# A change to a kernel

A Trainium2 kernel in raw Bass. Each change is traced through the code before it is run; then its result is given, and at the end why.

## The inputs

From the reference program:

~~~python
kernel_name = 'mk_decoder_postln_d1_seqx_r4_87f8f8'
~~~

The reference program's inputs, by name, type and shape:

~~~text
x: float32 [4, 512, 512]
ctx_1024: float32 [4, 512, 256]
L0_attn_q_weight: float32 [512, 512]
L0_attn_k_weight: float32 [512, 512]
L0_attn_v_weight: float32 [512, 512]
L0_attn_o_weight: float32 [512, 512]
L0_attn_q_bias: float32 [512]
L0_attn_k_bias: float32 [512]
L0_attn_v_bias: float32 [512]
L0_attn_o_bias: float32 [512]
L0_xattn_Wq: float32 [128, 256]
L0_xattn_bq: float32 [128]
L0_xattn_Wk: float32 [128, 256]
L0_xattn_bk: float32 [128]
L0_ffn_w_gate: float32 [2048, 512]
L0_ffn_w_up: float32 [2048, 512]
L0_ffn_w_down: float32 [512, 2048]
~~~

## The kernel

This version passes the check below. Parts that the changes do not touch are left out, as marked.

~~~python
from contextlib import ExitStack
import concourse.bass as bass
from concourse import mybir
F32 = mybir.dt.float32
BF16 = mybir.dt.bfloat16
ALU = mybir.AluOpType
ACT = mybir.ActivationFunctionType
AX = mybir.AxisListType
P = 128
NB, S, D = 4, 512, 512
T = NB * S
KD = D // P
# ... lines 13 to 24 left out
FF = 2048
FK = FF // P
MAGIC = 1.5 * 2.0 ** 23
# ... lines 28 to 30 left out
HRING, YRING, LAG1 = 6, 4, 4
# ... lines 32 to 35 left out
def decoder_layer(nc, io):
    whole = ExitStack()
    with whole:
# ... lines 39 to 59 left out
        pv_z3 = keep("pv_z3", [P, 2, S])
# ... lines 61 to 104 left out
        def need(eng, name, n):
            if n > 0:
                eng.wait_ge(E(name), n)
        def did(ins, name):
            ins.then_inc(E(name), 1)
# ... lines 110 to 125 left out
        class Decompose:
# ... lines 127 to 144 left out
            def wide(self, t, k):
                return t[:, k, :].unsqueeze(2).to_broadcast([P, NC, CHUNK])
# ... lines 147 to 149 left out
            def center(self, dve):
                link(dve, dve.tensor_tensor(self.bias[:], self.hi[:], self.lo[:], ALU.add))
# ... lines 152 to 158 left out
            def levels(self, dve):
# ... lines 160 to 163 left out
                dve.tensor_copy(self.top_bc[:], self.top[:].to_broadcast([NC, P])).then_inc(top_ready, 1)
# ... lines 165 to 176 left out
                tmax = self.tmax[:].unsqueeze(1).to_broadcast([P, KD, NC])
                go(dve.memset(self.frac[:], 2.0 ** (1 - LEVELS)))
                for j in range(LEVELS - 1):
                    go(dve.scalar_tensor_tensor(out=self.cond[:], in0=self.cmax[:], scalar=2.0 ** (LEVELS - 1 - j),
                                                in1=tmax, op0=ALU.mult, op1=ALU.is_gt))
                    go(dve.scalar_tensor_tensor(out=self.frac[:], in0=self.cond[:], scalar=2.0 ** (j + 1 - LEVELS),
                                                in1=self.frac[:], op0=ALU.mult, op1=ALU.add))
                go(dve.tensor_tensor(self.frac[:], self.frac[:],
                                     self.traw[:].unsqueeze(1).to_broadcast([P, KD, NC]), ALU.mult))
                go(dve.tensor_scalar(self.frac[:], self.frac[:], TINY, None, ALU.max))
                dve.reciprocal(self.cmax[:], self.frac[:])
                go(dve.tensor_tensor(self.frac[:], self.frac[:],
                                     self.rtb_all[:].unsqueeze(1).to_broadcast([P, KD, NC]), ALU.mult))
# ... lines 190 to 196 left out
            def finish(self, dve, i):
                k = self.ORDER[i]
                dve.wait_ge(rounded, i + 1)
                link(dve, dve.scalar_tensor_tensor(
                    out=n_T[:, k].rearrange("p b (c t) -> p (b c) t", t=CHUNK), in0=self.tile(k), scalar=-MAGIC,
                    in1=self.wide(self.frac, k), op0=ALU.add, op1=ALU.mult))
# ... lines 203 to 217 left out
        with stage:
# ... lines 219 to 313 left out
            def act_turn(act, B):
                need(act, f"turned_out{B % 2}", 16 * (B // 2))
                for n in range(KD):
                    need(act, "attn_T_mm", 4 * B + n + 1)
                    did(act.copy(e_turned[:, B % 2, n, :], TURN_BANK[n % 2]), "attn_T_sb")
# ... lines 319 to 339 left out
            def act_spread(act, i):
# ... lines 341 to 343 left out
                if i == 3:
                    act.copy(sbc[:, 1], s_col["o"][:].to_broadcast([P, KD, P]))
                act.copy(sbc[:, 0], rs[:, i, :].unsqueeze(2).to_broadcast([P, KD, P])).then_inc(bc_ready, 1)
# ... lines 347 to 355 left out
            def act_split_high(act, i):
                act.wait_ge(bias_step, 7 * i + 2)
                act.copy(split_of(i)[0:NC, :], b_tmp[:, 0, :]).then_inc(bias_step, 1)
            def act_split_middle(act, i):
                act.wait_ge(bias_step, 7 * i + 4)
                act.copy(b_bf[:], b_tmp[:, 1, :])
                act.copy(split_of(i)[NC:2 * NC, :], b_tmp[:, 1, :]).then_inc(bias_step, 1)
            def act_split_low(act, i):
                act.wait_ge(bias_step, 7 * i + 6)
                act.copy(split_of(i)[2 * NC:3 * NC, :], b_lo[:]).then_inc(bias_step, 1)
# ... lines 366 to 370 left out
            with nc.Block() as block:
                @block.sync
                def _(sp):
# ... lines 374 to 405 left out
                    for i, v in enumerate("qkv"):
                        sp.dma_start(b_rows[:, i, :], io[v + "b"].unsqueeze(0)).then_inc(rows_in, 16)
# ... lines 408 to 433 left out
                def _(act):
# ... lines 435 to 440 left out
                    act.copy(identb[:], identf[:]).then_inc(act_set, 1)
# ... lines 442 to 488 left out
                    act.copy(chunk_of[:].rearrange("p b t -> p (b t)"), chunk_stage)
                    act.wait_ge(w_used, 4)
                    act.copy(so_row[:], E_BANK[0])
                    act.copy(rso_row[:], ROW_BANK[0:NC, :])
                @block.gpsimd
                def _(pool):
# ... lines 495 to 498 left out
                    pool.memset(magic[:], MAGIC).then_inc(pool_set, 1)
# ... lines 500 to 527 left out
                def _(dve):
# ... lines 529 to 538 left out
                    def weight_round(i):
                        raw = xT[:, 0]
                        dve.wait_ge(rows_T, i + 1)
                        link(dve, dve.tensor_tensor(raw, wT_raw[:, i % 3], ROW_BANK.unsqueeze(1).to_broadcast([P, KD, D]), ALU.mult))
                        dve.tensor_scalar(w_int[WEIGHTS[i]][:].rearrange("p k c m -> p k (c m)"), raw, MAGIC, -MAGIC,
                                          ALU.add, ALU.add).then_inc(w_used, 1)
# ... lines 545 to 575 left out
                    dve.tensor_reduce(f_sum[:], f_abs[:], AX.X, ALU.add).then_inc(f_total, 1)
# ... lines 577 to 581 left out
        def chunk_wide(t, ct):
            return t[:, ct, :].unsqueeze(2).to_broadcast([P, CB, CHUNK])
# ... lines 584 to 592 left out
        def sp_spread(sp, m, rs_bc):
# ... lines 594 to 598 left out
            if b >= 2:
                need(sp, "n_done", 4 * (b - 1))
            sp.dma_start(rs_bc, rs_dram[m].unsqueeze(1).to_broadcast([HEADS // KD, HD, S])).then_inc(E("spread_in"), 16)
# ... lines 602 to 616 left out
        def dve_bias(dve, b, step):
            own = c_bias[:, :, CB * b:CB * b + CB]
            if step == 0:
                link(dve, dve.tensor_tensor(own, c_hi[:], c_lo[:], ALU.add))
# ... lines 621 to 636 left out
        def dve_top(dve, b, bank):
# ... lines 638 to 641 left out
            dve.tensor_copy(row, c_top[:].to_broadcast([CB, P])).then_inc(top_ready, 1)
# ... lines 643 to 650 left out
        def dve_levels(dve, b, step):
            def by_level(t):
                return t.rearrange("p l (k c) -> p l k c", k=KD)
            def each(ap, shape):
                return ap.to_broadcast(shape)
# ... lines 656 to 665 left out
            if step == 3:
                link(dve, dve.tensor_tensor(c_level[:], c_cmax[:].rearrange("p k c -> p (k c)").unsqueeze(1).to_broadcast([P, LEVELS - 1, KD * CB]),
                                            levels[:, 0].to_broadcast([P, LEVELS - 1, KD * CB]), ALU.mult))
            if step == 4:
                for k in range(KD):
                    last = dve.tensor_tensor(c_level[:, :, CB * k:CB * k + CB], c_level[:, :, CB * k:CB * k + CB],
                                             c_tmax[:].unsqueeze(1).to_broadcast([P, LEVELS - 1, CB]), ALU.is_gt)
                link(dve, last)
            if step == 5:
                link(dve, dve.tensor_tensor(c_level[:], c_level[:], levels[:, 1].to_broadcast([P, LEVELS - 1, KD * CB]), ALU.mult))
            if step == 6:
                link(dve, dve.tensor_reduce(c_frac[:].rearrange("p k c -> p (k c)"), c_level[:].rearrange("p l c -> p c l"),
                                            AX.X, ALU.add))
            if step == 7:
                link(dve, dve.scalar_tensor_tensor(out=c_frac[:], in0=c_frac[:], scalar=2.0 ** (1 - LEVELS),
                                                   in1=c_traw[:].unsqueeze(1).to_broadcast([P, KD, CB]), op0=ALU.add,
# ... lines 682 to 687 left out
            if step == 10:
                link(dve, dve.tensor_tensor(c_frac[:], c_frac[:], c_rtb[:].unsqueeze(1).to_broadcast([P, KD, CB]), ALU.mult))
        def pool_center(pool, b, ct):
            pool.wait_ge(bias_ready, b + 2)
            tile = chunked(ctx_T[:, b % 2, ct, :])
            wide = c_bias[:, ct, CB * b:CB * b + CB].unsqueeze(2).to_broadcast([P, CB, CHUNK])
# ... lines 694 to 703 left out
        def dve_n(dve, b, ct):
            need(dve, "rounded_c", 4 * b + ct + 1)
            did(dve.scalar_tensor_tensor(out=chunked(n_T[:, ct, b, :]), in0=chunked(ctx_T[:, b % 2, ct, :]),
                                         scalar=-MAGIC, in1=chunk_wide(c_frac, ct), op0=ALU.add, op1=ALU.mult), "n_done")
# ... lines 708 to 723 left out
        def dve_bias_o(dve, i, step, bank, bo_row, tmp, tmp_bf):
            o = bias_o[:].rearrange("p k m -> p (k m)")
            if step == 0:
                need(dve, "bo_mm", i + 1)
                need(dve, "wo_in", 32 * (i + 1))
                did(dve.tensor_tensor(tmp[:, 0, :], bank[0:NC, :], bo_row, ALU.add), "bo_read")
# ... lines 730 to 743 left out
        def load_wo(eng, woT, bo_row):
            eng.dma_start(woT, io["oT"].rearrange("(k p) o -> p k o", p=P)).then_inc(E("wo_in"), 16)
            eng.dma_start(bo_row, io["ob"].unsqueeze(0).to_broadcast([NC, D])).then_inc(E("wo_in"), 16)
        stage = ExitStack()
        with stage:
# ... lines 749 to 938 left out
            def act_high(act, t, c):
# ... lines 940 to 942 left out
                act.copy(parts[:, c, 0, :], y[:, c, :]).then_inc(hi_ready, 1)
            def act_middle(act, t, c):
                act.wait_ge(r1_ready, 2 * t.m + c + 1)
                act.copy(parts[:, c, 1, :], rest[:]).then_inc(mid_ready, 1)
# ... lines 947 to 981 left out
            def dve_y(dve, t, c):
# ... lines 983 to 985 left out
                dve.scalar_tensor_tensor(
# ... lines 987 to 989 left out
                    in1=tb_all[:, t.b, :].unsqueeze(2).to_broadcast([P, CB, CHUNK]),
# ... lines 991 to 1071 left out
            def sp_parts(sp, t):
                for c, pieces in enumerate((((0, 3, True), (1, 2, True), (2, 1, False)),
# ... lines 1074 to 1076 left out
                    for part, many, again in pieces:
                        src = parts[:, c, part:part + (1 if again else many), :]
                        if again:
                            src = src.to_broadcast([P, many, S])
# ... lines 1081 to 1123 left out
            def pool_ffn(pool, c):
                raw = f_ring[:, c % 2, :]
                need(pool, "f_round", c + 1)
                did(pool.tensor_scalar(raw, raw, MAGIC - 1.0, MAGIC + 1.0, ALU.max, ALU.min), "f_done")
                need(pool, "f_done", 2 * c + 1)
                did(pool.tensor_scalar(f_int_all[:, c, :], raw, -MAGIC, None, ALU.add), "f_done")
# ... lines 1130 to 1228 left out
        def pe_o(pe, B, n, bank):
            t = slice(n * P, (n + 1) * P)
            need(pe, "n_done", 4 * B + 4)
            need(pe, "bias_o_ready", B // 2 + 1)
            for k in range(KD):
                pe.matmul(bank, n_T[:, k, B, t], w_int["o"][:, k].rearrange("p c m -> p (c m)"), start=k == 0,
                          stop=False)
            did(pe.matmul(bank, chunk_of[:, B, t], bias_o[:].rearrange("p c m -> p (c m)"), start=False,
                          stop=True), "o_mm")
        def pe_x1_T(pe, B, n, bank):
            need(pe, "x1_ready", 4 * B + n + 1)
            need(pe, "x1_T_sb", 4 * B + n)
            for k in range(KD):
                last = pe.transpose(bank[:, k * P:(k + 1) * P], x1[:, n, k * P:(k + 1) * P], identf[:])
            did(last, "x1_T_mm")
        def act_x1_T(act, B, n, bank):
# ... lines 1245 to 1251 stand in the diff
            for k in range(KD):
                last = pe.matmul(bank, x1_T[:, k, t], attn_T[:, k, :], start=k == 0, stop=k == KD - 1)
            did(last, "xm_mm")
        def norm_sums(dve, src, s):
            link(dve, dve.bn_stats(stats[:, s, :], src))
            dve.memset(wait_cell[:], 0.0)
            link(dve, dve.bn_aggr(mv[:, s, :], stats[:, s, :]))
            did(dve.tensor_scalar(vare[:, s, :], mv[:, s, 1:2], EPS, None, ALU.add), f"var{s}")
        def norm_apply(dve, buf, s, idx, done):
            need(dve, f"rstd{s}", idx + 1)
            did(dve.tensor_scalar(buf, buf, mv[:, s, 0:1], rstd[:, s, :], ALU.subtract, ALU.mult), done)
        def pool_rstd(pool, s, idx):
            need(pool, f"var{s}", idx + 1)
            did(pool.tensor_tensor(rstd[:, s, :], vare[:, s, :], half[:], ALU.pow), f"rstd{s}")
        def dve_o(dve, B, n, bank):
# ... lines 1267 to 1274 left out
            link(dve, dve.tensor_tensor(x1[:, n, :], z[:], x1[:, n, :], ALU.add))
# ... lines 1276 to 1278 left out
        def dve_xm(dve, B, n, bank):
            i = 4 * B + n
            need(dve, "xm_mm", i + 1)
            if n == 0:
                need(dve, "d_read", 4 * (B - 1))
            did(dve.tensor_tensor(x2[:, B % 2, n, :], bank, x1[:, n, :], ALU.add), "xm_read")
            need(dve, "xm_read", i + 1)
            norm_sums(dve, x2[:, B % 2, n, :], 1)
        def dve_xm_norm(dve, B, n):
            norm_apply(dve, x2[:, B % 2, n, :], 1, 4 * B + n, "x2_ready")
        stage = ExitStack()
        with stage:
# ... lines 1291 to 1293 left out
            y4a = sb("y4a", [P, D])
            y4 = sb("y4", [P, D])
# ... lines 1296 to 1303 left out
            hz = sb("hz", [P, FK, S])
            q2_T = ctx_q2[:].bitcast(BF16).rearrange("p (k t) -> p k t", k=FK)
            h_max = sb("h_max", [P, S])
            h_abs = sb("h_abs", [P, 2, S])
            am1 = sb("am1", [P, KD])
            inv1 = sb("inv1", [P, KD])
            mul1 = sb("mul1", [P, KD])
            gate_tok = sb("gate_tok", [P, KD])
            up_tok = sb("up_tok", [P, 2, KD])
            am2 = sb("am2", [P, KD])
            inv2 = sb("inv2", [P, KD])
            mul2 = sb("mul2", [P, KD])
            down_tok = sb("down_tok", [P, KD])
            rs_bc = mul_bc[:].rearrange("p k t -> p (k t)")
# ... lines 1318 to 1323 stand in the diff
            TOP_BANK, MUL_BANK = psum[4], psum[5]
            LOW, FRONT = psum[6], psum[7]
            def token_tile(t):
                return slice(t * P, (t + 1) * P)
            def had_bank(t):
                return (LOW, FRONT)[t % 2]
            def pair_banks(p):
                return banks[:, 4:6, :] if p % 2 == 0 else banks[:, 0:2, :]
            def down_bank(b, t):
                return psum[6 + t % 2] if b == NB - 1 else LOW
            def butterfly(eng, dst, src, step):
                d = dst.rearrange("p (g s a) -> p s g a", s=2, a=step * P)
                r = src.rearrange("p (g s a) -> p s g a", s=2, a=step * P)
                for s, op in ((0, ALU.add), (1, ALU.subtract)):
                    last = eng.tensor_tensor(d[:, s], r[:, 0], r[:, 1], op)
                return last
            def pool_y4(pool, B, t):
# ... lines 1341 to 1346 stand in the diff
                did(butterfly(pool, y4[:], y4a[:], 2), "y4")
            def pe_t2(pe, B, t):
                i = 4 * B + t
                need(pe, "y4", i + 1)
                need(pe, "t2_sb", i)
                if t == 0:
                    need(pe, "h_ready", 16 * B)
                for k in range(KD):
                    last = pe.transpose(T2_BANK[:, k * P:(k + 1) * P], y4[:, k * P:(k + 1) * P], identf[:])
                did(last, "t2_mm")
            def act_t2(act, B, t):
                i = 4 * B + t
                need(act, "t2_mm", i + 1)
                need(act, "had_mm", i)
                did(act.copy(y4_T[:].rearrange("p k t -> p (k t)"), T2_BANK), "t2_sb")
            def pe_had(pe, B, t):
                i = 4 * B + t
                need(pe, "t2_sb", i + 1)
                if t == 0:
                    need(pe, "x1_T_sb", 4 * B + 4)
                    need(pe, "bo_read", 2 * min(B, 1))
                    need(pe, "d_read", 4 * (B - 1))
                elif t == 1:
                    need(pe, "xm_read", 4 * B + 4)
                else:
                    need(pe, "w1", i - 1)
                for k in range(KD):
                    last = pe.matmul(had_bank(t)[:, k * P:(k + 1) * P], y4_T[:, k, :], had[:], start=True, stop=True)
                did(last, "had_mm")
            def dve_quant1(dve, B, t):
                i = 4 * B + t
                a, v, m = am1[:, t:t + 1], inv1[:, t:t + 1], mul1[:, t:t + 1]
                need(dve, "had_mm", i + 1)
                link(dve, dve.tensor_reduce(a, had_bank(t), AX.X, ALU.max, apply_absolute_value=True))
                link(dve, dve.tensor_scalar(a, a, C1, EPS, ALU.mult, ALU.max))
                link(dve, dve.reciprocal(v, a))
                did(dve.tensor_scalar(m, v, 127.0, C1, ALU.mult, ALU.mult), "mul1")
            def dve_tok1(dve, B):
                need(dve, "row1_mm", B)
                dve.tensor_scalar(up_tok[:, B % 2, :], am1[:], ws_col[:, 1:2], C2 / 127.0, ALU.mult, ALU.mult)
                link(dve, dve.tensor_scalar(gate_tok[:], am1[:], ws_col[:, 0:1], 1.0 / 127.0, ALU.mult, ALU.mult))
                did(dve.tensor_copy(gate_bc[:], gate_tok[:].unsqueeze(2).to_broadcast([P, KD, P])), "bc1")
# ... lines 1389 to 1393 left out
            def pe_t3(pe, B, t):
                i = 4 * B + t
                need(pe, "w1", i + 1)
                need(pe, "t3_sb", i)
                if t == 0:
                    need(pe, "h_ready", 16 * B)
                for k in range(KD):
                    last = pe.transpose(T3_BANK[:, k * P:(k + 1) * P], w1[:, t % 2, k * P:(k + 1) * P], identf[:])
                did(last, "t3_mm")
            def act_t3(act, B, t):
# ... lines 1404 to 1406 left out
                did(act.activation(q1_T[:, :, token_tile(t)], T3_BANK.rearrange("p (k t) -> p k t", k=KD), ACT.Identity,
                                   bias=minus[:]), "t3_sb")
            def pe_row1(pe, B):
                need(pe, "bc1", B + 1)
                need(pe, "w1", 4 * B + 3)
                for t in range(KD):
                    last = pe.transpose(LOW[:, token_tile(t)], gate_bc[:, t, :], identf[:])
                did(last, "row1_mm")
            def act_row1(act, B):
                need(act, "row1_mm", B + 1)
                need(act, "gs", 16 * B)
                did(act.copy(gate_row[:], LOW), "row1_sb")
# ... lines 1419 to 1442 left out
                need(dve, "h1_mm", g + 1 - HRING)
                did(dve.tensor_tensor(h[:, g % HRING, :], G_BANK[i % 2], gate_row[:], ALU.mult), "gs")
            def act_silu(act, b, i):
                g = 16 * b + i
                need(act, "gs", g + 1)
                did(act.activation(h[:, g % HRING, :], h[:, g % HRING, :], ACT.Silu), "silu")
            def dve_h(dve, b, i):
                g = 16 * b + i
                need(dve, "silu", g + 1)
                need(dve, "u_mm", g + 1)
                did(dve.tensor_tensor(h[:, g % HRING, :], U_BANK[i % 2], h[:, g % HRING, :], ALU.mult), "h_ready")
            def pe_h1(pe, b, i):
                g = 16 * b + i
                need(pe, "h_ready", g + 1)
# ... lines 1457 to 1463 stand in the diff
            def act_y(act, b, i):
                g = 16 * b + i
                need(act, "h1_mm", g + 1)
                need(act, f"z_in{g % YRING}", 16 * (g // YRING))
                did(act.copy(y[:, g % YRING, :], H_BANK[i % 2]), "y_sb")
# ... lines 1469 to 1475 stand in the diff
                    for q in range(YRING):
                        need(pe, f"z_in{q}", 16 * (FK // YRING) * (b + 1))
                    need(pe, "y_sb", 16 * b + 16)
                elif p == 1:
                    need(pe, "gs", 16 * b + 16)
                else:
                    need(pe, "h_abs", 8 * b + p - 1)
                for a in range(2):
                    last = pe.matmul(pair_banks(p)[:, a, :], I8_h16[:], hz[:, 2 * p + a, :], start=True, stop=True)
                did(last, "h2_mm")
            def act_h2(act, b, p):
                need(act, "h2_mm", 8 * b + p + 1)
                did(act.copy(hz[:, 2 * p:2 * p + 2, :], pair_banks(p)), "h2_sb")
                need(act, "maxed", 16 * b + 2 * p)
                need(act, "bias_o_ready", 2)
                did(act.activation(h_abs[:], pair_banks(p), ACT.Abs), "h_abs")
# ... lines 1492 to 1501 left out
            def pe_top(pe, b):
                need(pe, "maxed", 16 * b + 16)
                need(pe, "h_abs", 8 * b + 7)
                for t in range(KD):
                    last = pe.transpose(TOP_BANK[:, token_tile(t)], h_max[:, token_tile(t)], identf[:])
                did(last, "top_mm")
            def dve_quant2(dve, b):
                up = up_tok[:, b % 2, :]
                need(dve, "top_mm", b + 1)
                did(dve.tensor_reduce(am2[:], TOP_BANK.rearrange("p (t c) -> p t c", c=P), AX.X, ALU.max), "top_read")
                need(dve, "top_read", b + 1)
                link(dve, dve.tensor_tensor(am2[:], am2[:], up, ALU.mult))
                link(dve, dve.tensor_scalar(am2[:], am2[:], EPS, None, ALU.max))
                link(dve, dve.reciprocal(inv2[:], am2[:]))
                link(dve, dve.scalar_tensor_tensor(out=mul2[:], in0=inv2[:], scalar=127.0, in1=up, op0=ALU.mult,
                                              op1=ALU.mult))
                need(dve, "row2_mm", b)
                did(dve.tensor_copy(mul_bc[:], mul2[:].unsqueeze(2).to_broadcast([P, KD, P])), "bc2")
                need(dve, "d_read", 4 * b)
                link(dve, dve.tensor_scalar(down_tok[:], am2[:], ws_col[:, 2:3], 1.0 / 127.0, ALU.mult, ALU.mult))
            def pe_row2(pe, b):
                need(pe, "bc2", b + 1)
# ... lines 1524 to 1534 stand in the diff
                need(act, "scaled2", 4 * b + t + 1)
                did(act.activation(tile, tile, ACT.Identity, bias=magic[:]), "q2_round")
# ... lines 1537 to 1550 stand in the diff
                            need(pe, "row1_sb", NB)
                        else:
                            need(pe, "d_read", i - 1)
                    else:
                        need(pe, "d_read", i)
                        need(pe, "row1_sb", b + 2)
                for k in range(8 * part, 8 * part + 8):
                    last = pe.matmul(down_bank(b, t), q2_T[:, k, token_tile(t)], f_int["down"][:, k * D:(k + 1) * D],
                                     start=k == 0, stop=k == FK - 1)
                if part:
                    did(last, "d_mm")
            def dve_final(dve, b, t):
                i = 4 * b + t
                need(dve, "d_mm", i + 1)
                need(dve, f"stored{i % 2}", 16 * (i // 2))
                did(dve.scalar_tensor_tensor(out=z3[:, i % 2, :], in0=down_bank(b, t), scalar=down_tok[:, t:t + 1],
                                             in1=x2[:, b % 2, t, :], op0=ALU.mult, op1=ALU.add), "d_read")
                need(dve, "d_read", i + 1)
                norm_sums(dve, z3[:, i % 2, :], 2)
            def dve_final_norm(dve, b, t):
                i = 4 * b + t
                norm_apply(dve, z3[:, i % 2, :], 2, i, "res")
            out_rows = io["out"].rearrange("(i p) d -> i p d", p=P)
# ... lines 1574 to 1583 stand in the diff
                    need(pe, "row1_sb", 1)
                    pe_red(pe, 3, LOW)
                if i == 7:
                    pe_ctx_top(pe, 3, LOW)
                if i == 9:
                    need(pe, "tmax_read", 4)
                    pe_all_tops(pe, 1, LOW)
                if i == 12:
                    pe_bias_o(pe, 1, LOW, woT)
            def dve_tail(dve, i):
                if i == 0:
                    for which in range(2):
                        dve_extreme(dve, 15, which)
                for step in {1: (0, 1, 2, 3), 2: range(4, 11)}.get(i, ()):
                    dve_levels(dve, 2, step)
                for step in {3: range(4), 4: (4, 5)}.get(i, ()):
# ... lines 1600 to 1604 left out
                for step in {9: range(6), 10: range(6, 11)}.get(i, ()):
# ... lines 1606 to 1608 left out
                for step in {13: (0, 1), 14: (2, 3), 15: (4, 5)}.get(i, ()):
# ... lines 1610 to 1613 left out
            def act_tail(act, i):
                for b, at in ROUND_AT.items():
                    if 0 <= i - at < KD:
                        act_round(act, b, i - at)
            def pool_tail(pool, i):
                for b, at in SCALE_AT.items():
                    if 0 <= i - at < 2:
                        pool_scale(pool, b, 2 * (i - at))
                        pool_scale(pool, b, 2 * (i - at) + 1)
                if 0 <= i - CENTER_AT < KD:
                    pool_center(pool, 3, i - CENTER_AT)
            def pe_first(pe, b):
                B = b + 1
# ... lines 1627 to 1632 stand in the diff
                    if B < NB and i in O_AT:
                        n = O_AT[i]
                        if n == 0:
                            need(pe, "row1_sb", B)
                        else:
                            need(pe, "x1_T_sb", 4 * B + n)
# ... lines 1639 to 1661 stand in the diff
                B = b + 1
                for i in range(FK):
# ... lines 1664 to 1671 stand in the diff
                        dve_o(dve, B, O_AT[i], FRONT)
                    if B < NB and i - 1 in O_AT:
                        dve_o_norm(dve, B, O_AT[i - 1])
                    if b and i - 2 in DOWN_END:
# ... lines 1676 to 1681 stand in the diff
            def pool_first(pool, b):
                B = b + 1
                for i in range(FK):
                    if b and i - 1 in DOWN_END:
                        pool_rstd(pool, 2, 4 * (b - 1) + DOWN_END[i - 1])
                    if B < NB and i in O_AT:
                        pool_rstd(pool, 0, 4 * B + O_AT[i])
                    if b == 0:
# ... lines 1690 to 1779 stand in the diff
                    load_attn(sp, 0)
                    sp_rsums(sp, 14)
                    sp_sums(sp, 15)
                    load_wo(sp, woT, bo_row)
                    sp_spread(sp, 14, rs_bc)
                    sp_rsums(sp, 15)
                    sp.dma_start(I8_h16[:], io["I8_h16"]).then_inc(E("h16_in"), 16)
                    sp_spread(sp, 15, rs_bc)
                    for b in range(NB):
                        B = b + 1
                        if B < NB:
                            load_x(sp, B)
                            load_attn(sp, B)
                        for i in range(FK):
                            if i >= LAG1 + 1:
                                sp_shuffle(sp, b, i - LAG1 - 1)
                            if b and i - 3 in DOWN_END:
                                sp_store(sp, 4 * (b - 1) + DOWN_END[i - 3])
                        for i in range(FK - LAG1 - 1, FK):
# ... lines 1799 to 1805 left out
                @block.scalar
                def _(act):
                    for t in range(KD):
                        act_x1_T(act, 0, t, LOW)
                    act_t2(act, 0, 0)
                    for t in range(KD):
                        if t + 1 < KD:
                            act_t2(act, 0, t + 1)
                        act_w1(act, 0, t)
                        act_t3(act, 0, t)
                    act_row1(act, 0)
                    for b in range(NB - 1):
                        act_first(act, b)
# ... lines 1819 to 1829 stand in the diff
                def _(pool):
                    pool.memset(minus[:], -MAGIC).then_inc(pool_set, 1)
                    pool.memset(half[:], -0.5).then_inc(pool_set, 1)
                    pool.wait_ge(pool_set, 3)
                    for t in range(KD):
                        pool_rstd(pool, 0, t)
                    pool_norm(pool, 14, rs_bc)
                    for t in range(KD):
                        pool_rstd(pool, 1, t)
                        pool_y4(pool, 0, t)
                    pool_norm(pool, 15, rs_bc)
                    for b in range(NB - 1):
                        pool_first(pool, b)
# ... lines 1843 to 1845 left out
                    for t in range(KD):
                        pool_rstd(pool, 2, 4 * b + t)
                @block.vector
                def _(dve):
# ... lines 1850 to 1855 left out
                    for t in range(KD):
                        dve_xm(dve, 0, t, FRONT)
                        dve_xm_norm(dve, 0, t)
                        if t < 2:
                            for which in range(2):
                                dve_extreme(dve, 13 + t, which)
                    for t in range(KD):
                        dve_quant1(dve, 0, t)
                    dve_tok1(dve, 0)
                    for b in range(NB - 1):
                        dve_first(dve, b)
                        dve_second(dve, b)
                    b = NB - 1
                    dve_first(dve, b)
                    for p in range(8):
                        dve_max(dve, b, p)
# ... lines 1872 to 1880 stand in the diff
                def _(pe):
                    for t in range(KD):
                        pe_o(pe, 0, t, psum[2 + t])
                    pe_x1_T(pe, 0, 0, LOW)
                    for t in range(KD - 1):
                        pe_xm(pe, 0, t, FRONT)
                        pe_x1_T(pe, 0, t + 1, LOW)
                    pe.wait_ge(pool_set, 3)
                    pe_t2(pe, 0, 0)
                    pe_xm(pe, 0, KD - 1, FRONT)
                    pe_had(pe, 0, 0)
                    need(pe, "h16_in", 16)
                    for t in range(1, KD):
                        pe_t2(pe, 0, t)
                        pe_had(pe, 0, t)
                        pe_t3(pe, 0, t - 1)
                    pe_t3(pe, 0, KD - 1)
                    pe_row1(pe, 0)
                    for b in range(NB - 1):
                        pe_first(pe, b)
# ... lines 1901 to 1908 stand in the diff
                    pe_row2(pe, b)
                    for t in range(KD):
                        pe_down(pe, b, t, 0)
                        pe_down(pe, b, t, 1)
def build(nc, arrays):
    io = {n: nc.dram_tensor(f"in_{n}_dram", a.shape, mybir.dt.from_np(a.dtype), kind="ExternalInput").ap()
          for n, a in arrays.items()}
    io["out"] = nc.dram_tensor("out_0_dram", (T, D), F32, kind="ExternalOutput").ap()
    decoder_layer(nc, io)
def lay_out(inputs):
    import numpy as np
    def turn(a):
        return np.ascontiguousarray(np.swapaxes(np.asarray(a), -1, -2))
# ... lines 1922 to 1928 left out
    out["I8_h16"] = np.kron(np.eye(P // FK), h[:FK, :FK]).astype(np.float32)
# ... lines 1930 to 1939 left out
    for f in FFN:
        a = turn(inputs[f"L0_ffn_w_{f}"])
        if f == "down":
            a = a.reshape(FK, P // FK, FK, D).transpose(2, 1, 0, 3).reshape(FF, D)
# ... lines 1944 to 1955 left out
~~~

## The check

Each version is built for the chip and then run in the instruction-level simulator with its race detector on. The run must end, and the outputs must be finite and agree with the reference within bounds. A version can fail by a data race, a semaphore race, a deadlock, NaN or inf, wrong values, a read of memory that it has not written, or a refusal by the build. The simulator fills memory that was never written with NaN and refuses most reads of bytes that still belong to an earlier tile. The race detector takes semaphore waits and drains, with what follows from them, as order. Queue order serves between TensorE's matmuls and transposes, except in the row-tile case below; on another engine it does not order a compute instruction's write after an earlier compute instruction's read, whatever the distance. It also counts as data races, when nothing orders them, two engines on one PSUM bank and 32-partition quadrant, reads included; two matmuls from different row tiles of one tiling mode into one bank and quadrant; and two Pool instructions in which different Q7 cores both read or both write the same 16 partitions, the cores being counted from each operand's start partition. A wait on an engine's compute instruction covers its earlier compute instructions. Most reads of SBUF or PSUM bytes last written under another tensor's name are refused, padding included.

## Change 1, to the kernel above

~~~diff
--- before.py
+++ after.py
@@ -1245,7 +1245,7 @@
             need(act, "x1_T_mm", 4 * B + n + 1)
             did(act.copy(x1_T[:, :, n * P:(n + 1) * P], bank.rearrange("p (k t) -> p k t", k=KD)), "x1_T_sb")
         def pe_xm(pe, B, n, bank):
-            need(pe, "x1_T_sb", 4 * B + n + 1)
+            need(pe, "x1_T_sb", 4 * B + (n + 1 if B == 0 else KD))
             need(pe, "attn_in", 16 * (B + 1))
             need(pe, "xm_read", 4 * B + n)
             t = slice(n * P, (n + 1) * P)
@@ -1318,6 +1318,7 @@
             woT = x2[:, 1]
             bo_row, bo_bf = z3[0:NC, 0, :], z3[0:NC, 1, 0:D // 2].bitcast(BF16)
             bo_tmp = h_abs[0:NC]
+            mul_row = y4a
             C1, C2 = float(D) ** -0.5, float(FF) ** -0.5
             G_BANK, U_BANK, H_BANK = psum[0:2], psum[2:4], psum[4:6]
             T2_BANK, T3_BANK = psum[2], psum[3]
@@ -1341,6 +1342,7 @@
                 i = 4 * B + t
                 need(pool, "x2_ready", i + 1)
                 need(pool, "y4", i)
+                need(pool, "scaled2", 4 * (B - 1))
                 did(butterfly(pool, y4a[:], x2[:, B % 2, t, :], 1), "y4a")
                 need(pool, "y4a", i + 1)
                 need(pool, "t2_mm", i)
@@ -1457,7 +1459,7 @@
                 if i == 0:
                     need(pe, "top_read", b)
                 elif i == 1:
-                    need(pe, "scaled2", 4 * b)
+                    need(pe, "mul_sb", b)
                 if i >= 2:
                     need(pe, "y_sb", g - 1)
                 did(pe.matmul(H_BANK[i % 2], had[:], h[:, g % HRING, :], start=True, stop=True), "h1_mm")
@@ -1469,7 +1471,8 @@
             def sp_shuffle(sp, b, i):
                 g = 16 * b + i
                 need(sp, "y_sb", g + 1)
-                need(sp, "q2_ready", 4 * b)
+                need(sp, "q2_ready", 2 * b)
+                need(sp, "q2_dve", 2 * b)
                 sp.dma_start(hz[i::FK], y[:, g % YRING, :]).then_inc(E(f"z_in{g % YRING}"), 16)
             def pe_h2(pe, b, p):
                 if p == 0:
@@ -1524,11 +1527,15 @@
                 for t in range(KD):
                     last = pe.transpose(MUL_BANK[:, token_tile(t)], mul_bc[:, t, :], identf[:])
                 did(last, "row2_mm")
+            def act_mul(act, b):
+                need(act, "row2_mm", b + 1)
+                need(act, "y4", 4 * min(b + 2, NB))
+                did(act.copy(mul_row[:], MUL_BANK), "mul_sb")
             def dve_scale2(dve, b, t):
                 tile = hz[:, :, token_tile(t)]
-                need(dve, "row2_mm", b + 1)
+                need(dve, "mul_sb", b + 1)
                 need(dve, "h2_sb", 8 * b + 8)
-                did(dve.tensor_tensor(tile, tile, MUL_BANK[:, token_tile(t)].unsqueeze(1).to_broadcast([P, FK, P]),
+                did(dve.tensor_tensor(tile, tile, mul_row[:, token_tile(t)].unsqueeze(1).to_broadcast([P, FK, P]),
                                       ALU.mult), "scaled2")
             def act_round2(act, b, t):
                 tile = hz[:, :, token_tile(t)]
@@ -1537,14 +1544,21 @@
             def act_q2(act, b, t):
                 tile = hz[:, :, token_tile(t)]
                 i = 4 * b + t
-                need(act, "q2_round", i + 1)
+                need(act, "q2_round", 2 * b + t // 2 + 1)
                 need(act, "n_done", 16)
                 need(act, "d_mm", i - 3)
                 did(act.activation(q2_T[:, :, token_tile(t)], tile, ACT.Identity, bias=minus[:]), "q2_ready")
+            def dve_q2(dve, b, t):
+                i = 4 * b + t
+                need(dve, "scaled2", i + 1)
+                need(dve, "d_mm", i - 3)
+                need(dve, "n_done", 16)
+                did(dve.tensor_scalar(q2_T[:, :, token_tile(t)], hz[:, :, token_tile(t)], MAGIC, -MAGIC, ALU.add,
+                                      ALU.add), "q2_dve")
             def pe_down(pe, b, t, part):
                 i = 4 * b + t
                 if part == 0:
-                    need(pe, "q2_ready", i + 1)
+                    need(pe, ("q2_ready", "q2_dve")[t % 2], 2 * b + t // 2 + 1)
                     if b == NB - 1:
                         if t < 2:
                             need(pe, "d_read", 4 * b)
@@ -1574,10 +1588,13 @@
             def sp_store(sp, i):
                 need(sp, "res", i + 1)
                 sp.dma_start(out_rows[i], z3[:, i % 2, :]).then_inc(E(f"stored{i % 2}"), 16)
-            DOWN_AT = {4: (0, 0), 5: (0, 1), 7: (1, 0), 8: (1, 1), 10: (2, 0), 11: (2, 1), 13: (3, 0), 14: (3, 1)}
+            DOWN_AT = {5: (0, 0), 6: (0, 1), 7: (1, 0), 8: (1, 1), 10: (2, 0), 11: (2, 1), 12: (3, 0), 13: (3, 1)}
             DOWN_END = {i: t for i, (t, part) in DOWN_AT.items() if part}
-            O_AT = {3: 0, 6: 1, 9: 2, 12: 3}
-            TURN_AT = {5: 0, 8: 1, 11: 2, 14: 3}
+            O_AT = {2: 0, 5: 1, 8: 2, 11: 3}
+            TURN_AT = {4: 0, 7: 1, 10: 2, 13: 3}
+            XM_AT = {14: 0, 15: 1}
+            H1_AT = {4: (0,), 5: (1,), 6: (2,), 7: (3,), 8: (4,), 9: (5,), 10: (6, 7), 11: (8,), 12: (9, 10), 13: (11,),
+                     14: (12,), 15: (13,)}
             CENTER_AT, SCALE_AT, ROUND_AT = 3, {2: 1, 3: 10}, {2: 3, 3: 11}
             def pe_tail(pe, i):
                 if i == 5:
@@ -1627,6 +1644,8 @@
                 for i in range(FK):
                     pe_gate_up(pe, b, i)
                     if b and i == 0:
+                        pe_top(pe, b - 1)
+                    if b and i == 1:
                         pe_row2(pe, b - 1)
                     if b and i in DOWN_AT:
                         pe_down(pe, b - 1, *DOWN_AT[i])
@@ -1639,23 +1658,26 @@
                         pe_o(pe, B, n, FRONT)
                     if B < NB and i in TURN_AT:
                         pe_x1_T(pe, B, TURN_AT[i], FRONT)
-                    if i >= LAG1:
-                        pe_h1(pe, b, i - LAG1)
+                    if B < NB and i in XM_AT:
+                        pe_xm(pe, B, XM_AT[i], FRONT)
+                    for h1 in H1_AT.get(i, ()):
+                        pe_h1(pe, b, h1)
                     if b == 0:
                         pe_tail(pe, i)
             def act_first(act, b):
                 B = b + 1
                 for i in range(FK):
                     act_silu(act, b, i)
-                    if b and 0 < i < 9:
-                        if i % 2:
-                            act_round2(act, b - 1, i // 2)
-                        else:
-                            act_q2(act, b - 1, i // 2 - 1)
+                    if b and i == 1:
+                        act_mul(act, b - 1)
+                    if b and i in (3, 5):
+                        act_round2(act, b - 1, i - 3)
+                    if b and i in (4, 6):
+                        act_q2(act, b - 1, i - 4)
                     if B < NB and i in TURN_AT:
                         act_x1_T(act, B, TURN_AT[i], FRONT)
-                    if i >= LAG1:
-                        act_y(act, b, i - LAG1)
+                    for h1 in H1_AT.get(i, ()):
+                        act_y(act, b, h1)
                     if b == 0:
                         act_tail(act, i)
             def dve_first(dve, b):
@@ -1664,8 +1686,12 @@
                     dve_gs(dve, b, i)
                     if i:
                         dve_h(dve, b, i - 1)
-                    if b and i < 4:
-                        dve_scale2(dve, b - 1, i)
+                    if b and i == 0:
+                        dve_quant2(dve, b - 1)
+                    if b and 2 <= i < 6:
+                        dve_scale2(dve, b - 1, i - 2)
+                    if b and i in (4, 6):
+                        dve_q2(dve, b - 1, i - 3)
                     if b and i - 1 in DOWN_END:
                         dve_final(dve, b - 1, DOWN_END[i - 1])
                     if B < NB and i in O_AT:
@@ -1676,6 +1702,8 @@
                         dve_final_norm(dve, b - 1, DOWN_END[i - 2])
                     if b == 0:
                         dve_tail(dve, i)
+                    if B < NB and i == FK - 1:
+                        dve_xm(dve, B, 0, FRONT)
                 if b:
                     dve_final_norm(dve, b - 1, KD - 1)
                 dve_h(dve, b, FK - 1)
@@ -1690,90 +1718,88 @@
                         pool_tail(pool, i)
             def pe_second(pe, b):
                 B = b + 1
-                pe_h1(pe, b, 12)
-                pe_h1(pe, b, 13)
-                pe_xm(pe, B, 0, FRONT)
                 pe_h1(pe, b, 14)
                 pe_h1(pe, b, 15)
-                pe_xm(pe, B, 1, FRONT)
+                pe_xm(pe, B, 2, FRONT)
+                pe_xm(pe, B, 3, FRONT)
+                pe_t2(pe, B, 0)
                 pe_h2(pe, b, 0)
+                pe_had(pe, B, 0)
                 pe_h2(pe, b, 1)
-                pe_xm(pe, B, 2, FRONT)
-                pe_t2(pe, B, 0)
+                pe_t2(pe, B, 1)
                 pe_h2(pe, b, 2)
-                pe_h2(pe, b, 3)
-                pe_had(pe, B, 0)
-                pe_t2(pe, B, 1)
-                pe_xm(pe, B, 3, FRONT)
-                pe_h2(pe, b, 4)
                 pe_had(pe, B, 1)
                 pe_t2(pe, B, 2)
-                pe_h2(pe, b, 5)
+                pe_h2(pe, b, 3)
                 pe_t3(pe, B, 0)
                 pe_had(pe, B, 2)
-                pe_h2(pe, b, 6)
+                pe_h2(pe, b, 4)
                 pe_t2(pe, B, 3)
                 pe_t3(pe, B, 1)
+                pe_h2(pe, b, 5)
+                pe_had(pe, B, 3)
+                pe_h2(pe, b, 6)
+                pe_t3(pe, B, 2)
                 pe_h2(pe, b, 7)
-                pe_had(pe, B, 3)
-                pe_t3(pe, B, 2)
-                pe_top(pe, b)
                 pe_t3(pe, B, 3)
                 pe_row1(pe, B)
             def act_second(act, b):
                 B = b + 1
-                for i in range(12, 16):
-                    act_y(act, b, i)
+                act_y(act, b, 14)
+                act_y(act, b, 15)
+                act_t2(act, B, 0)
                 act_h2(act, b, 0)
                 act_h2(act, b, 1)
-                act_t2(act, B, 0)
-                act_h2(act, b, 2)
-                act_h2(act, b, 3)
                 act_t2(act, B, 1)
                 act_w1(act, B, 0)
-                act_h2(act, b, 4)
+                act_h2(act, b, 2)
                 act_t2(act, B, 2)
-                act_h2(act, b, 5)
+                act_h2(act, b, 3)
                 act_t3(act, B, 0)
                 act_w1(act, B, 1)
-                act_h2(act, b, 6)
+                act_h2(act, b, 4)
                 act_t2(act, B, 3)
                 act_t3(act, B, 1)
                 act_w1(act, B, 2)
-                act_h2(act, b, 7)
+                act_h2(act, b, 5)
+                act_h2(act, b, 6)
                 act_t3(act, B, 2)
                 act_w1(act, B, 3)
+                act_h2(act, b, 7)
                 act_t3(act, B, 3)
                 act_row1(act, B)
             def dve_second(dve, b):
                 B = b + 1
-                dve_xm(dve, B, 0, FRONT)
                 dve_xm_norm(dve, B, 0)
                 dve_xm(dve, B, 1, FRONT)
+                dve_xm_norm(dve, B, 1)
+                dve_xm(dve, B, 2, FRONT)
+                dve_xm_norm(dve, B, 2)
+                dve_xm(dve, B, 3, FRONT)
+                dve_xm_norm(dve, B, 3)
                 dve_max(dve, b, 0)
-                dve_xm_norm(dve, B, 1)
+                dve_quant1(dve, B, 0)
                 dve_max(dve, b, 1)
-                dve_xm(dve, B, 2, FRONT)
                 dve_max(dve, b, 2)
-                dve_xm_norm(dve, B, 2)
+                dve_quant1(dve, B, 1)
                 dve_max(dve, b, 3)
-                dve_quant1(dve, B, 0)
-                dve_xm(dve, B, 3, FRONT)
                 dve_max(dve, b, 4)
-                dve_xm_norm(dve, B, 3)
-                dve_quant1(dve, B, 1)
+                dve_quant1(dve, B, 2)
                 dve_max(dve, b, 5)
-                dve_quant1(dve, B, 2)
+                dve_quant1(dve, B, 3)
+                dve_tok1(dve, B)
                 dve_max(dve, b, 6)
                 dve_max(dve, b, 7)
-                dve_quant1(dve, B, 3)
-                dve_tok1(dve, B)
-                dve_quant2(dve, b)
             def pool_second(pool, b):
                 B = b + 1
-                for t in range(KD):
-                    pool_rstd(pool, 1, 4 * B + t)
-                    pool_y4(pool, B, t)
+                pool_rstd(pool, 1, 4 * B)
+                pool_rstd(pool, 1, 4 * B + 1)
+                pool_y4(pool, B, 0)
+                pool_rstd(pool, 1, 4 * B + 2)
+                pool_y4(pool, B, 1)
+                pool_rstd(pool, 1, 4 * B + 3)
+                pool_y4(pool, B, 2)
+                pool_y4(pool, B, 3)
             with nc.Block() as block:
                 @block.sync
                 def _(sp):
@@ -1819,11 +1845,12 @@
                         act_second(act, b)
                     b = NB - 1
                     act_first(act, b)
-                    for i in range(FK - LAG1, FK):
-                        act_y(act, b, i)
+                    act_y(act, b, 14)
+                    act_y(act, b, 15)
                     for p in range(8):
                         act_h2(act, b, p)
-                    for t in range(KD):
+                    act_mul(act, b)
+                    for t in (0, 2):
                         act_round2(act, b, t)
                         act_q2(act, b, t)
                 @block.gpsimd
@@ -1872,9 +1899,11 @@
                     dve_quant2(dve, b)
                     dve_scale2(dve, b, 0)
                     dve_scale2(dve, b, 1)
+                    dve_q2(dve, b, 1)
+                    dve_scale2(dve, b, 2)
+                    dve_scale2(dve, b, 3)
+                    dve_q2(dve, b, 3)
                     for t in range(KD):
-                        if t + 2 < KD:
-                            dve_scale2(dve, b, t + 2)
                         dve_final(dve, b, t)
                         dve_final_norm(dve, b, t)
                 @block.tensor
@@ -1901,8 +1930,8 @@
                         pe_second(pe, b)
                     b = NB - 1
                     pe_first(pe, b)
-                    for i in range(FK - LAG1, FK):
-                        pe_h1(pe, b, i)
+                    pe_h1(pe, b, 14)
+                    pe_h1(pe, b, 15)
                     for p in range(8):
                         pe_h2(pe, b, p)
                     pe_top(pe, b)
~~~

### Trace

1. Hunks in order.
   - `pe_xm`: the `x1_T_sb` wait becomes `4 * B + KD` for B > 0.
   - `mul_row = y4a` gives that SBUF tensor a second use.
   - `pool_y4`: new `scaled2` wait before writing `y4a`.
   - `pe_h1`, i == 1: waits on `mul_sb` instead of `scaled2` (psum[5]).
   - `sp_shuffle`: waits on `q2_ready` and `q2_dve`, 2 * b each (`hz`).
   - New `act_mul`; `dve_scale2` reads `mul_row`; `act_q2` is renumbered; new `dve_q2`; `pe_down` picks its semaphore by parity.
   - Tables `DOWN_AT`, `O_AT` and `TURN_AT` move; new `XM_AT` and `H1_AT`.
   - First-phase code: `pe_top` at 0, `pe_row2` at 1, `dve_quant2` at 0, scales at 2..5, xm at 14 and 15.
   - Second-phase code is reordered on PE, ACT, DVE and Pool. The tails follow.

2. `y4a` shared with `mul_row`. `act_mul(b')` waits `y4` >= 4 * min(b'+2, 4): 8, 12, 16, 16. For b' up to 2, `pool_second(b')` has by then produced y4 for B = b'+1, a total of 4(b'+2). The increment sits on the butterfly that reads `y4a`, so the copy follows that read. For b' = 0 and 1 the next writer is `pool_y4` with B = b'+2, which waits `scaled2` >= 4(b'+1), all four reads; after `act_mul(2)` it is `act_mul(3)`, whose `row2_mm` >= 4 follows `bc2` from `dve_quant2(3)`, behind those reads on DVE. Both shapes are [P, 512] fp32 and one tensor name holds the bytes. Closed.

3. Banks 4 and 5. `pe_top(b-1)` waits `maxed` and `h_abs` and writes psum[4]; `pe_h1` i = 0 waits `top_read` >= b. `pe_row2(b-1)` writes psum[5]; `pe_h1` i = 1 waits `mul_sb` >= b, the copy that reads it. Closed for both.

4. Does `pe_gate_up(b, 0)`, now ahead of `pe_top`, overwrite psum[0] while ACT still reads pair 7? Its own waits are left out. It consumes `q1_T` of all tokens, whose last writer is `act_t3(B, 3)`, and in `act_second` that call follows `act_h2(b, 7)`. A wait for that data also covers the bank reads. No fault rests on this.

5. The q2 split. In block b' ACT serves t = 0, 2 and DVE t = 1, 3. `pe_down` waits for 2b'+1, 2b'+1, 2b'+2, 2b'+2 on the right semaphore. `dve_q2` waits `scaled2` >= i+1 and `d_mm` >= i-3, the previous down on the same tile. `sp_shuffle` waits for both halves before refilling `hz`. `weight_round` uses the same MAGIC, -MAGIC pair. Closed.

6. Deadlock check of the h1 path. At PE i = 12, h1 10 needs `y_sb` for y 8, issued by ACT at i = 11. `dve_gs` 15 needs h1 9, issued at PE i = 12. ACT's y 12 at i = 14 needs shuffle 8, which SP reaches at i = 13, before the store at 14. At PE i = 15, `pe_xm(B, 1)` needs `xm_read` 4B+1 from DVE i = 15, whose `dve_gs` 15 and `dve_h` 14 depend only on work already issued. No cycle.

7. Second phase. `pe_had(B, 2)` needs `w1` 4B+1; ACT does w1 0 after h2 1, and DVE does quant1 0 after max 0. `pe_had(B, 3)` needs `w1` 4B+2, before ACT's h2 4. ACT's `w1` 3 needs quant1 3, which follows max 5, fed by h2 5 earlier on ACT. No cycle here either.

8. FRONT. Turn 3 is at 13 and xm 0 at 14. `x1_T_sb` >= 4B+4 covers the ACT read of the bank. The `x2` half is guarded by `d_read` >= 4(B-1), and `dve_final` t = 3 is now at DVE i = 14, before the xm at 15. Closed.

9. The moved table now needs its consumers run by hand. `DOWN_END` was {5: 0, 8: 1, 11: 2, 14: 3} and is now {6: 0, 8: 1, 11: 2, 13: 3}. In `dve_first`, `if b and i - 2 in DOWN_END` calls `dve_final_norm(dve, b - 1, DOWN_END[i - 2])`. The old key 14 would need i = 16, outside the loop, so tile 3 was normalised by the line after the loop: `if b: dve_final_norm(dve, b - 1, KD - 1)`. The new key 13 gives i = 15, inside the loop, and the line after the loop is untouched. Tile 3 is therefore normalised twice in every block with b >= 1.

10. What does the second call do? `norm_apply` waits only for `rstd2` >= idx+1, already met by Pool's single `pool_rstd` at i = 14. It rewrites `z3[:, 1, :]` in place and increments `res` again. At b = 1 the increments give 1, 2, 3, 4 and then an extra 5.

11. First consequence, block b = 2. `sp_store(4)` at SP i = 9 waits `res` >= 5, already met. Its other order comes from shuffle 4, which needs y 4, an ACT instruction at i = 8 behind `silu` 8 and so behind `dve_gs` 8. The norm of tile 4 is issued at DVE i = 8, after `dve_gs(8)`. Nothing makes the DMA read of `z3[:, 0, :]` follow that norm's write.

12. Second consequence, b = 3. There is no `dve_xm` at i = 15, so the two norms of `z3[:, 1, :]` stand back to back with no wait covering the first. The Trainium skill's Vector page warns that the DRAIN does not make a same-engine read-after-write safe. For b = 1 and 2 the `xm_read` wait between them does order the pair.

13. Could the store of tile 3 in b = 1 race even earlier? It waits `res` >= 4, met by the first norm, while the second rewrites the tile. Its place on SP is in the left-out lines after the loop; if it stands behind the last shuffle it is ordered, since shuffle 15 descends from `dve_h` 15. That case stays open, but steps 11 and 12 do not depend on it.

14. Weighing. The new sharing of `y4a`, the q2 split and the reorderings close. The doubled norm is certain. It gives unordered accesses to `z3` in block 2 at the latest, and also twice-normalised rows. The values are compared only at the end of the run, while the race detector works during it. The forecast is a data race, with wrong values as the lesser alternative.

Verdict before the run: it fails with a data race (chance of passing: 3 in 100).

### Result

The version failed with a data race.

~~~text
RaceCondition: Single-core race (core 0)
WRITE(pv_z3) without proper synchronization with prior op READ(pv_z3) that updates c_stored0 to 48, but this WRITE only waited on c_stored0 >= 32. The prior op is SDMA packets on HWDGE queue of SP (qSPDynamicHW) engines 0,1,2,3,4,5,6,7,8,9,10,11,12,13,14,15 (#426 on engine 0).
Prior Instruction I-8447 :  SP DMACopy wait:S[c_res]>=5 out=[dt.float32@out_0_dram_set+262144:[[512, 128], [1, 512]]] in=[dt.float32@pv_z3_set:[[1024, 128], [1, 512]]] queue=qSPDynamicHW mode=Copy oob_is_err=True cce_op=AluOpType.bypass single_packet=False ant_dge_precooked=True  update:S[c_stored0]+=16
Current Instruction I-10599 : DVE TensorScalarPtr wait:S[c_rstd2]>=5 out=[dt.float32@pv_z3_set:[[1024, 128], [1, 512]]] in=[dt.float32@pv_z3_set:[[1024, 128], [1, 512]], dt.float32@mv_set+4:[[6, 128], [1, 1]], dt.float32@rstd_set+2:[[3, 128], [1, 1]]] op0=AluOpType.subtract reverse0=False op1=AluOpType.mult reverse1=False apply_transpose=False is_tensor_scalar_addr=False is_scalar_tensor_tensor=False is_tensor_tensor_scan=False negate_second_output=False  update:S[c_res]++1
~~~

## Trying a fix

Steps 9 to 11 found it. I-8447 is `sp_store` of tile 4 (offset 262144 = 4 * 128 * 512), released at `c_res` >= 5 by the surplus increment; I-10599, waiting `c_rstd2` >= 5, is that tile's norm. The post-loop call must go, since key 13 already normalises tile 3.

~~~diff
--- before.py
+++ after.py
@@ -1705,6 +1705,4 @@
                     if B < NB and i == FK - 1:
                         dve_xm(dve, B, 0, FRONT)
-                if b:
-                    dve_final_norm(dve, b - 1, KD - 1)
                 dve_h(dve, b, FK - 1)
             def pool_first(pool, b):
~~~

Each tile now gets one norm and one `res` increment, so `sp_store(4)` at `res` >= 5 follows the norm of tile 4. In blocks 1 to 3 the norm at i = 15 follows Pool's `pool_rstd` at i = 14; block 0 needs none. No wait or buffer is added. The run stopped in block 2, so a fault in block 3 or the tails may still be hidden, as may one in left-out store lines. Their printed counts agree, so passing is likely. Chance of passing: 88 in 100.

The patched version passed the check.

The run confirms that removing the surplus norm is enough for block 3 and the tails as well, in the simulator; the patched version was not run on a chip. The patch cures the fault: each tile is normalised once and raises `res` once. It gives up no overlap and no part of the change, since tile 3 keeps its earlier norm inside the loop. The printed code shows no other place to mend.

## Why change 1 failed

The deciding rule comes from the code and the message: a wait for at least a count that one engine's compute instructions raise in order covers the increments up to that count and not the later ones, so once a surplus increment comes before the intended one, the wait no longer orders what follows after the intended instruction. Before the change each tile raised `res` exactly once, so the store's count could be reached only after its own tile's norm. A chip would be harmed: the program itself normalises tile 3 twice, and nothing keeps a store from taking rows before their norm.

The trace in hindsight. The forecast was right, and by the right cause. Step 9 decided it by running the consumers of the moved table, and step 11 named the very pair that the detector reported.

Step 12 names a second fault, two back-to-back norms in b = 3; the patched version lacks it, since one norm remains. It was not reported, as the run stopped in block 2. Step 13 rests on left-out SP lines; the message names tile 4, so the tile 3 store was likely ordered. Step 4 infers the waits of `pe_gate_up` from left-out lines; the patched version shows only that the check accepts them.

To carry over. When a schedule table's keys move, run every consumer that tests `i - k in table` to the loop's end, together with any peeled call after the loop. Count each tile's increments of the shared counting semaphore.
